# A change to a kernel

A Trainium2 kernel in raw Bass. Each change is traced through the code before it is run; then its result is given, and at the end why.

## The inputs

The reference program's inputs, by name, type and shape:

~~~text
x: float32 [32, 64, 256]
cond_64: float32 [32, 64]
mask_BxS_bf1: bool [32, 64]
L0_cond_g_norm: float32 [256]
L0_cond_Wq: float32 [256, 1024]
L0_cond_Wkv: float32 [256, 128]
L0_cond_q_scale: float32 [64]
L0_cond_k_scale: float32 [64]
L0_cond_null_attn_bias: float32 [16]
L0_cond_w0: float32 [1, 256]
L0_cond_b0: float32 [256]
L0_cond_g0: float32 [256]
L0_cond_w1: float32 [256, 256]
L0_cond_b1: float32 [256]
L0_cond_g1: float32 [256]
L0_cond_w2: float32 [256, 16]
L0_cond_b2: float32 [16]
L0_cond_Wout: float32 [1024, 256]
L0_cond_g_out: float32 [256]
L0_attn_Wq: float32 [256, 256]
L0_attn_Wk: float32 [256, 256]
L0_attn_Wv: float32 [256, 256]
L0_attn_Wo: float32 [256, 256]
L0_attn_decay_logit: float32 []
L0_attn_out_scale: float32 []
L0_cond2_wt: float32 [8, 256]
L0_cond2_wg: float32 [8, 64]
L0_cond2_w_gate: float32 [8, 256, 128]
L0_cond2_w_up: float32 [8, 256, 128]
L0_cond2_w_down: float32 [8, 128, 256]
L0_cond2_sw_gate: float32 [256, 256]
L0_cond2_sw_up: float32 [256, 256]
L0_cond2_sw_down: float32 [256, 256]
L0_ffn_W1: float32 [256, 1024]
L0_ffn_b1: float32 [1024]
L0_ffn_W2: float32 [1024, 256]
L0_ffn_b2: float32 [256]
~~~

## The kernel

This version passes the check below. Parts that the changes do not touch are left out, as marked.

~~~python
import concourse.bass as bass
from concourse import mybir
from contextlib import ExitStack
F32 = mybir.dt.float32
F32R = mybir.dt.float32r
U32 = mybir.dt.uint32
U8 = mybir.dt.uint8
ALU = mybir.AluOpType
ACT = mybir.ActivationFunctionType
AX_X = mybir.AxisListType.X
P = 128
B, S, D = 32, 64, 256
T = B * S
NT = T // P
KD = D // P
H, DH = 16, 64
HP = H // 2
NK = S + 1
QKV = H * DH + 2 * DH
NB3 = 3
# ... lines 21 to 23 left out
E, M = 8, 128
NS = 2
U = NS + E
# ... lines 27 to 32 left out
BIG = 1.5e38
EPS = 1e-5
BANK = 512
def adaln_attention_ffn(nc, a, out):
    ctx = ExitStack()
    with ctx:
        def sb(name, shape, dt=F32, scope=ctx):
            return scope.enter_context(nc.sbuf_tensor(name, shape, dt))
        xs = sb("xs", [P, NT, D])
        ident = sb("ident", [P, P])
        wu_h = sb("wu_h", [P, U, 3 * D], F32R)
        wt_h = sb("wt_h", [P, KD, P], F32R)
        wt_l = sb("wt_l", [P, KD, P], F32R)
        wgT = sb("wgT", [DH, P])
        condT = sb("condT", [DH, B])
        sel = sb("sel", [2 * E, E, P], F32R)
        iota_e = sb("iota_e", [P, E])
        b1c = sb("b1c", [P, FB])
# ... lines 51 to 60 stand in the diff
            def s1(name, shape, dt=F32):
                return sb(name, shape, dt, first)
            stage = s1("stage", [P, 3 * D])
            wqkv_h = s1("wqkv_h", [P, KD, QKV], F32R)
            wqkv_l = s1("wqkv_l", [P, KD, QKV], F32R)
            wout_h = s1("wout_h", [P, HP, D], F32R)
            wout_l = s1("wout_l", [P, HP, D], F32R)
            mqk = s1("mqk", [P, KD, D])
            wvo_h = s1("wvo_h", [P, KD, D], F32R)
            wvo_l = s1("wvo_l", [P, KD, D], F32R)
            nvw = s1("nvw", [H, D])
            nvsel = s1("nvsel", [P, HP, H])
            bias = s1("bias", [P, H, NK])
            biasm = s1("biasm", [P, H, NK])
            mneg = s1("mneg", [P, NT, NK])
            decay = s1("decay", [P, P])
            colsc = s1("colsc", [P, 32])
            ones = s1("ones", [P, 1])
            half = s1("half", [P, H + 1])
            st6 = s1("st6", [P, 2, 6])
            mv = s1("mv", [P, 2, 2])
            ve1 = s1("ve1", [P, 1])
            ve2 = s1("ve2", [P, 1])
            rs1 = s1("rs1", [P, 1])
# ... lines 85 to 96 left out
            kblk = s1("kblk", [P, 2, 2 * NK])
            vblk_h = s1("vblk_h", [P, 2, 2, P], F32R)
            vblk_l = s1("vblk_l", [P, 2, 2, P], F32R)
            sim = s1("sim", [P, H, NK])
# ... lines 101 to 112 left out
            with ExitStack() as early2:
                def s2(name, shape, dt=F32):
                    return sb(name, shape, dt, early2)
                rows = s2("rows", [DH, 5, D])
                h0 = s2("h0", [DH, D])
# ... lines 118 to 120 left out
                b2h = s2("b2h", [DH, H])
                relp = s2("relp", [DH, H])
                relT = s2("relT", [H, 2 * DH])
                goutr = s2("goutr", [P, D])
                wvo_f = s2("wvo_f", [P, KD, D])
                wt_raw = s2("wt_raw", [P, KD, P])
                nkB = s2("nkB", [P, DH])
# ... lines 128 to 134 stand in the diff
            oT_l = s1("oT_l", [P, HP, P], F32R)
        w1_h = sb("w1_h", [P, KD, INTER], F32R)
        w1_l = sb("w1_l", [P, KD, INTER], F32R)
# ... lines 138 to 142 left out
        x1T_h = sb("x1T_h", [P, KD, GT], F32R)
# ... lines 144 to 168 left out
        yT_h = sb("yT_h", [P, KD, GT], F32R)
        yT_l = sb("yT_l", [P, KD, GT], F32R)
        obuf = sb("obuf", [P, TG, D])
# ... lines 172 to 179 stand in the diff
                    st1 mv1 ln1_ve ln1_rs xn xnT xnT_h xnT_l qkv sq ss ss_c rn qn kn2 v_h
                    kT_t kT kblk vblk qT_t qT sim_t biasm sim mx simc pe den rden pr
                    pT_t pT_h pT_l pnT_t pnT av_t oT_h oT_l wo_t st2 mv2 ln2_ve ln2_rs zn
# ... lines 183 to 186 left out
        def wait(e, name, count):
            if not isinstance(count, int) or count > 0:
                e.wait_ge(sems[name], count)
        def settle(e):
            e.memset(carrier[:, :], 0.0)
        def dma_wait(e, name, n):
            e.wait_ge(sems[name], 16 * n)
        def done(ins, name):
            ins.then_inc(sems[name], 1)
        def load(e, dst, src, name):
            e.dma_start(dst, src).then_inc(sems[name], 16)
        def chain(e, own):
            counts = {}
            def link(ins, name=own):
                counts[name] = counts.get(name, 0) + 1
# ... lines 202 to 218 stand in the diff
                for half_step in range(2):
                    body(2 * r + (STEADY0 + half_step), (STEADY0 + half_step) % 2, lambda off: True, (r + (STEADY0 - SPLIT0) // 2, half_step))
            for i in range(STEADY0 + 2 * PAIRS, LAST_I + 1):
                edge(i)
        def groups(e, body):
            body(0, True)
# ... lines 225 to 229 left out
        def at_tile(t3, i):
            if isinstance(i, int):
                return t3[:, i, :]
            return t3[:, bass.ds(i, 1), :].rearrange("p o d -> p (o d)")
        def split_passes(e, dst, stat, mov, start, stop, **kw):
            e.matmul(dst, stat[0], mov[0], start=start, stop=False, **kw)
            e.matmul(dst, stat[0], mov[1], start=False, stop=False, **kw)
# ... lines 237 to 243 stand in the diff
            if u >= 2:
                wait(e, "down_t", n - 1)
            wait(e, "f2_c", 2 * g)
            done(e.activation(hh[:, par, :], hw[:, par, :], ACT.Copy), "hh")
        block = ctx.enter_context(nc.Block())
        @block.sync
        def _(e):
            x_v = a["x"].rearrange("(t two) s d -> (two s) t d", two=2)
            def kp(name):
# ... lines 253 to 274 stand in the diff
                for k in range(KD):
                    load(e, wt_raw[:, k, 0:E], a["m_wt"][:, k * P:(k + 1) * P].rearrange("e p -> p e"), "ld_late")
                load(e, wgT[:, 0:E], a["m_wg"].rearrange("e g -> g e"), "ld_late")
                load(e, condT[:, :], a["cond"].rearrange("b g -> g b"), "ld_late")
                load(e, b1c[:, :], a["f_b1"].rearrange("(j p) -> p j", p=P), "ld_late")
            load(e, b2r[:, :], row("f_b2", P), "ld_late")
            wait(e, "v_rel", 1)
# ... lines 282 to 284 left out
            dma_wait(e, "st_rel", 1)
# ... lines 286 to 298 left out
            for u in range(NS):
                wait(e, "unit", u)
                load_unit(gate_s, up_s, down_s, bass.ds(u, 1))
            with e.Fori(0, E) as x:
                wait(e, "unit", x + NS)
                load_unit(gate_e, up_e, down_e, bass.ds(x, 1))
            wait(e, "x1", NT)
            wait(e, "unit", U)
# ... lines 307 to 315 left out
            dma_wait(e, "st_out", G)
        @block.gpsimd
        def _(e):
            link = chain(e, "pc")
            def diagonal(t, pattern, base, cm):
                return e.affine_select(out=t, in_=t, compare_op=ALU.not_equal, fill=1.0, base=base,
                                       pattern=pattern, channel_multiplier=cm)
# ... lines 323 to 391 stand in the diff
                    done(e.tensor_tensor(at_tile(wu_h, u), stage[:, :], ones[:, :].to_broadcast([P, 3 * D]), ALU.mult), "unit_h")
# ... lines 393 to 406 stand in the diff
                        last = e.tensor_tensor(kblk[head, :, r * NK:r * NK + S], kT[head, :].rearrange("p (b s) -> p b s", b=2),
                                               colsc[head, KQS:KQS + 1].rearrange("p (o s) -> p o s", o=1).to_broadcast([DH, 2, S]), ALU.mult)
                    done(last, "kblk")
                    wait(e, "kblk", i + 1)
                if live(-2):
# ... lines 412 to 424 stand in the diff
                    done(e.tensor_tensor(rn[:, :], sc[:, :], half[:, :], ALU.pow), "rn")
                if live(2):
                    wait(e, "ln1_ve", i + 3)
                    wait(e, "xn", i + 2)
                    done(e.tensor_tensor(rs1[:, :], ve1[:, :], half[:, 0:1], ALU.pow), "ln1_rs")
                if live(0):
                    wait(e, "rden", i + 1)
                    wait(e, "pnT_t", i)
                    for lo, n, dst in ((0, S, pr[:, 0:H * S]), (S, 1, pr[:, H * S:H * NK])):
# ... lines 434 to 442 stand in the diff
                                     .to_broadcast([P, TG, D]), ALU.add), "xb")
                for u in range(U):
                    wait(e, "hh", U * g + u + 1)
                    done(e.tensor_tensor(hl[:, u % 2, :], hw[:, u % 2, :], hh[:, u % 2, :].bitcast(F32), ALU.subtract), "hl")
                for j in range(FB):
                    wait(e, "fh", FB * g + j + 1)
                    done(e.tensor_tensor(hl[:, j % 2, :], hw[:, j % 2, :], hh[:, j % 2, :].bitcast(F32), ALU.subtract), "fl")
            groups(e, group)
# ... lines 451 to 477 stand in the diff
                    for c in range(2):
                        wait(e, "qT_t", 2 * i + c + 1)
                        done(e.activation(qT[:, 4 * c:4 * c + 4, :], bank[4 + c][:, :].rearrange("p (b t) -> p b t", b=4), ACT.Copy), "qT")
                if live(1):
                    wait(e, "xnT", i + 2)
                    wait(e, "qkv", NB3 * (i + 1))
# ... lines 484 to 496 left out
                def squares(c):
                    if c == 0:
                        wait(e, "ss", i + 1)
                    wait(e, "qkv", NB3 * (i + 1) + c + 1)
# ... lines 501 to 521 left out
                if live(1):
                    wait(e, "av_t", 2 * i)
                    wait(e, "qkv", NB3 * (i + 2))
                    for b, r in ((0, 0), (0, 1), (1, 0), (1, 1)):
                        last = e.activation(vblk_h[r * DH:(r + 1) * DH, 1 - par, b, r * DH:(r + 1) * DH],
                                            bank[NB3][b * S:(b + 1) * S, QB - DH:QB], ACT.Copy)
                    done(last, "v_h")
# ... lines 529 to 538 stand in the diff
            def x_upper(g, k):
                wait(e, "up_t", U * g)
                wait(e, "x1T_t", KD * g + k + 1)
                done(e.activation(x1T_h[:, k, :], bank[4 + k][:, :], ACT.Copy), "x1T_h")
# ... lines 543 to 545 left out
            def router_weights(g):
                wait(e, "wT_t", g + 1)
                wait(e, "wb_t", E * g)
# ... lines 549 to 553 left out
            def group(g, more):
# ... lines 555 to 567 left out
                for k in range(KD):
                    wait(e, "down_t", U * g + U)
                    done(e.activation(yT_h[:, k, :], bank[k][:, :], ACT.Copy), "yT_h")
                for j in range(FB):
                    wait(e, "fr", FB * g + j + 1)
                    wait(e, "down_t", U * g + U)
# ... lines 574 to 581 left out
        @block.vector
        def _(e):
# ... lines 584 to 648 stand in the diff
                settle(e)
                done(e.bn_aggr(mv[:, n, :], st6[:, n, :]), m)
                wait(e, m, t + 1)
                wait(e, rs_taken, t)
                done(e.tensor_scalar(ve[:, :], mv[:, n, 1:2], EPS, None, ALU.add), ve_ready)
            def body(i, par, live, part):
                if live(0):
                    wait(e, "kT_t", i + 1)
                    wait(e, "kblk", i)
# ... lines 658 to 672 left out
                if live(0):
                    wait(e, "biasm", i + 1)
                    wait(e, "pe", i)
                    for c in range(NB3):
                        n = min(QH, H - QH * c)
                        wait(e, "sim_t", NB3 * i + c + 1)
                        done(e.tensor_tensor(sim[:, QH * c:QH * c + n, :], bank[1 + c][:, 0:n * NK].rearrange("p (h k) -> p h k", k=NK),
                                               biasm[:, QH * c:QH * c + n, :], ALU.add), "sim")
                    wait(e, "sim", NB3 * (i + 1))
# ... lines 682 to 694 left out
                if live(1):
                    wait(e, "sq", NB3 * (i + 2))
# ... lines 697 to 714 left out
                if live(2):
                    if isinstance(i, int) and i + 2 < 4:
                        dma_wait(e, "ld_x0", 1)
                    elif isinstance(i, int):
                        dma_wait(e, "ld_x1", 1)
                    wait(e, "xn", i + 2)
                    layer_norm_stats(at_tile(xs, i + 2), 0, i + 2, "st1", "mv1", "ln1_ve", ve1, "ln1_rs")
                if live(1):
# ... lines 723 to 734 left out
                    for b, r in ((0, 0), (0, 1), (1, 0), (1, 1)):
                        at_b = (slice(r * DH, (r + 1) * DH), 1 - par, b, slice(r * DH, (r + 1) * DH))
                        last = e.tensor_tensor(vblk_l[at_b], bank[NB3][b * S:(b + 1) * S, QB - DH:QB], vblk_h[at_b].bitcast(F32), ALU.subtract)
                    done(last, "vblk")
                if live(2):
# ... lines 740 to 748 stand in the diff
                subtract(pick(w1_l, w2_l), fstage[:, c, :], pick(w1_h, w2_h), "f_l")
            def tokens(g):
                wait(e, "x1T_t", KD * g)
                done(e.tensor_copy(xg[:, :, :], xs[:, span(g * TG, TG), :]), "xg")
# ... lines 753 to 809 left out
            def group(g, more):
                def unit(u):
                    n = U * g + u
                    par = u % 2
# ... lines 814 to 825 left out
                    else:
                        done(e.tensor_tensor(hu[:, :], lk[:, :], bank[6 + par][:, :], ALU.mult), "hu")
                        wait(e, "hu", E * g + u - NS + 1)
                        wait(e, "wb_t", E * g + u - NS + 1)
# ... lines 830 to 844 left out
                for j in range(FB):
# ... lines 846 to 848 left out
                    else:
                        wait(e, "hl", U * g + U)
# ... lines 851 to 854 left out
                wait(e, "st_out", 16 * g)
# ... lines 856 to 861 left out
        def _(e):
            wait(e, "p_const", 1)
            dma_wait(e, "ld_mlp", 8)
            for n in range(2):
                wait(e, "a_sil", n + 1)
                for k in range(KD):
                    last = e.transpose(bank[0][:, k * DH:(k + 1) * DH], h1[:, k * P:(k + 1) * P], ident[0:DH, 0:DH])
                done(last, "t_hT")
                wait(e, "v_hT", n + 1)
                for k in range(KD):
                    last = e.matmul(bank[7][0:DH, 0:(D, H)[n]], hT[:, k, :], (raw_w1, w2p)[n][:, k, :], start=k == 0, stop=k == KD - 1)
# ... lines 873 to 901 stand in the diff
                    wait(e, "pnT", i - 1)
                    for c in range(HP):
                        split_passes(e, bank[6][:, 0:D], (oT_h[:, c, :], oT_l[:, c, :]), (wout_h[:, c, :], wout_l[:, c, :]), c == 0, False)
                    done(e.matmul(bank[6][:, 0:D], pnT[:, :], nvw[:, :], start=False, stop=True), "wo_t")
# ... lines 906 to 923 left out
                if live(-3):
                    wait(e, "uT", i - 2)
                    wait(e, "oT_l", 2 * (i - 1) if live(-2) else 2 * NT)
# ... lines 927 to 929 left out
                if live(0):
                    wait(e, "kblk", i + 1)
# ... lines 932 to 944 left out
                if live(-1):
                    wait(e, "pr", i)
                    wait(e, "qT", 2 * (i + 1) if live(0) else 2 * NT)
                    wait(e, "xnT_l", i + 2 if live(1) else NT)
# ... lines 949 to 954 left out
                if live(1):
                    wait(e, "xnT_l", i + 2)
                    for c in range(NB3):
                        wait(e, "sim", NB3 * i + c + 1)
# ... lines 959 to 971 left out
                if live(-2):
                    wait(e, "zn", i - 1)
                    wait(e, "pnT", i if live(-1) else NT)
                    wait(e, "xnT_l", i + 2 if live(1) else NT)
# ... lines 976 to 978 left out
                if live(-3):
                    wait(e, "rT_l", i - 2)
                    wait(e, "pT_l", 2 * i if live(-1) else 2 * NT)
                    for k in range(KD):
                        last = split_passes(e, bank[4][:, 0:D], (rT_h[:, k, :], rT_l[:, k, :]), (wvo_h[:, k, :], wvo_l[:, k, :]), k == 0, k == KD - 1)
                    done(last, "vo_t")
                if live(-2):
                    wait(e, "znT", i - 1)
                    wait(e, "pT_l", 2 * i if live(-1) else 2 * NT)
                    for j in range(KD):
# ... lines 989 to 1002 stand in the diff
            def x_transpose(g):
                wait(e, "xg", g + 1)
                wait(e, "gs", U * g)
# ... lines 1006 to 1015 left out
            def logits_transpose(g):
                wait(e, "lgT", g + 1)
                wait(e, "hw", U * g)
# ... lines 1019 to 1028 left out
                logits(0, k)
            logits_transpose(0)
            def group(g, more):
# ... lines 1032 to 1037 stand in the diff
                        wait(e, "gs", n - 1)
                    for o, name, b in ((0, "gate_t", 4), (D, "up_t", 6)):
                        if b == 6:
                            if u < 2:
                                wait(e, "obuf", 2 * (g - 1) + par + 1)
                            elif u - 2 < NS:
                                wait(e, "hw", n - 1)
                            else:
                                wait(e, "hu", E * g + u - 2 - NS + 1)
# ... lines 1047 to 1050 left out
                def down(u):
                    wait(e, "hl", U * g + u + 1)
# ... lines 1053 to 1058 left out
                def spread(u):
                    wait(e, "wT", g + 1)
                    wait(e, "hw", U * g + u)
# ... lines 1062 to 1138 left out
~~~

## The check

Each version is built for the chip and then run in the instruction-level simulator with its race detector on. The run must end, and the outputs must be finite and agree with the reference within bounds. A version can fail by a data race, a semaphore race, a deadlock, NaN or inf, wrong values, a read of memory that it has not written, or a refusal by the build. The simulator fills memory that was never written with NaN and refuses most reads of bytes that still belong to an earlier tile.

## Change 1, to the kernel above

~~~diff
--- before.py
+++ after.py
@@ -51,10 +51,10 @@
         b2r = sb("b2r", [P, D])
         carrier = sb("carrier", [P, 1])
         with ExitStack() as early:
+            raw_w1 = sb("raw_w1", [P, KD, D], scope=early)
             raw_qkv = sb("raw_qkv", [P, KD, QKV], scope=early)
             raw_out = sb("raw_out", [P, HP, D], scope=early)
             raw_att = sb("raw_att", [P, 4, KD, D], scope=early)
-            raw_w1 = sb("raw_w1", [P, KD, D], scope=early)
             woT = sb("woT", [P, KD, D], scope=early)
         wu_l = sb("wu_l", [P, U, 3 * D], F32R)
         with ExitStack() as first:
@@ -128,7 +128,7 @@
                 nksq = s2("nksq", [P, DH])
                 nullb = s2("nullb", [P, H])
                 mask_u = s2("mask_u", [P, NT, S], U8)
-                zeros = s2("zeros", [P, 2 * P])
+                zeros = s2("zeros", [P, 2, 2, P])
             pT_h = s1("pT_h", [P, HP, P], F32R)
             pT_l = s1("pT_l", [P, HP, P], F32R)
             oT_h = s1("oT_h", [P, HP, P], F32R)
@@ -172,8 +172,8 @@
         bank = [ctx.enter_context(nc.psum_tensor(f"bank{i}", [P, BANK], F32)) for i in range(8)]
         rel_dram = nc.dram_tensor("rel_scratch", (H, S, S), F32, kind="Internal")
         sems = {}
-        for n in """ld_x0 ld_x1 ld_qkv ld_out ld_att ld_mlp ld_cols ld_mask ld_null ld_late st_rel ld_bias ld_u ld_f st_out
-                    pc vc ac p_const p_nrn p_ln p_dec p_nkk p_bias p_mneg p_sel v_nss v_nkk v_ln v_hn v_hT v_rel
+        for n in """ld_x0 ld_x1 ld_gn ld_qkv ld_out ld_att ld_mlp ld_cols ld_mask ld_null ld_late st_rel ld_bias ld_u ld_f st_out
+                    pc vc ac p_const p_selr p_nrn p_ln p_dec p_nkk p_nvsel v_sel v_zero v_nss v_nkk v_ln v_hn v_hT v_rel
                     v_exp v_rawqkv v_wout v_mqk v_wvof v_wvo v_neglog v_ln_in v_lnd v_lin
                     a_sil a_qkvh a_wouth a_wvoh a_e1 a_e2 a_decay a_nvw a_wth v_wtl
                     t_hT t_mlp t_woT t_mqk t_vo t_nvw t_rel v_woT unit_h unit
@@ -202,17 +202,19 @@
                 done(ins, name)
                 e.wait_ge(sems[name], counts[name])
             return link
-        GN, GO, KSC, QSC, DLG, OSC, NKC, NSS, NRN, KQS, LNV, LNR, POS, GOS, NKK, NX, MXN, ABX, EXA, LNA, LND, EX1 = (
-            0, 2, 4, 5, 6, 7, 8, 9, 10, 11, 12, 13, 14, 15, 17, 18, 19, 20, 21, 22, 23, 24)
+        GN, GO, KSC, QSC, DLG, OSC, NKC, NSS, NRN, KQS, LNV, LNR, POS, GOS, NKK, NX, MXN, ABX, EXA, LNA, LND, EX1, NVC = (
+            0, 2, 4, 5, 6, 7, 8, 9, 10, 11, 12, 13, 14, 15, 17, 18, 19, 20, 21, 22, 23, 24, 25)
         def col(c, n=P):
             return colsc[0:n, c:c + 1]
         FIRST_I, LAST_I = -2, NT + 2
         STEADY0, STEADY1 = 4, NT - 3
         PAIRS = (STEADY1 - STEADY0 + 1) // 2
-        SPLIT0 = 2
-        def pipeline(e, body):
+        SPLIT0 = 0
+        def pipeline(e, body, after={}):
             def edge(i):
-                body(i, i % 2, lambda off: 0 <= i + off < NT, divmod(i - SPLIT0, 2) if SPLIT0 <= i < SPLIT0 + 2 * E else None)
+                body(i, i % 2, lambda off: 0 <= i + off < NT, divmod(i - SPLIT0, 2) if i >= SPLIT0 else None)
+                if i in after:
+                    after[i]()
             for i in range(FIRST_I, STEADY0):
                 edge(i)
             with e.Fori(0, PAIRS) as r:
@@ -237,7 +239,7 @@
             return e.matmul(dst, stat[1], mov[0], start=False, stop=stop, **kw)
         RV_EXP = 3
         RV_PER_GROUP = RV_EXP + 14
-        DENSE_AT = (3, 5, 7, 9)
+        DENSE_AT = (2, 4, 6, 8)
         def round_unit(e, g, u):
             n, par = U * g + u, u % 2
             wait(e, "hw", n + 1)
@@ -253,22 +255,37 @@
                 return a[name].rearrange("(k p) n -> p k n", p=P)
             def row(name, n):
                 return a[name].rearrange("(o d) -> o d", o=1).to_broadcast([n, a[name].shape[0]])
-            load(e, xs[:, 0:4, :], x_v[:, 0:4, :], "ld_x0")
-            load(e, raw_qkv[:, :, 0:H * DH], kp("c_Wq"), "ld_qkv")
-            load(e, raw_qkv[:, :, H * DH:QKV], kp("c_Wkv"), "ld_qkv")
+            def column(c, src, lo=0, n=P, name="ld_cols"):
+                load(e, colsc[lo:lo + n, c:c + 1], src, name)
+            with nc.allow_non_contiguous_dma(reason="small columns"):
+                load(e, colsc[:, GN:GN + KD], a["c_g_norm"].rearrange("(k p) -> p k", p=P), "ld_gn")
             load(e, rows[:, 0, :], a["c_w0"].to_broadcast([DH, D]), "ld_mlp")
             for n, name in enumerate(("c_b0", "c_g0", "c_b1", "c_g1")):
                 load(e, rows[:, 1 + n, :], row(name, DH), "ld_mlp")
             load(e, raw_w1[:, :, :], kp("c_w1"), "ld_mlp")
             load(e, w2p[:, :, :], kp("c_w2"), "ld_mlp")
             load(e, b2h[:, :], row("c_b2", DH), "ld_mlp")
+            load(e, xs[:, 0:4, :], x_v[:, 0:4, :], "ld_x0")
+            load(e, raw_qkv[:, :, 0:H * DH], kp("c_Wq"), "ld_qkv")
+            load(e, raw_qkv[:, :, H * DH:QKV], kp("c_Wkv"), "ld_qkv")
             mask_v = a["mask"].rearrange("(t two) s -> two t s", two=2)
             for b in range(2):
                 load(e, mask_u[b * S:(b + 1) * S, :, :], mask_v[b:b + 1, :, :].to_broadcast([S, NT, S]), "ld_mask")
-            load(e, raw_out[:, :, :], kp("c_Wout"), "ld_out")
+            with nc.allow_non_contiguous_dma(reason="small columns"):
+                load(e, colsc[:, GO:GO + KD], a["c_g_out"].rearrange("(k p) -> p k", p=P), "ld_cols")
+                for lo in (0, DH):
+                    column(KSC, a["c_k_scale"].rearrange("(p o) -> p o", o=1), lo, DH)
+                    column(QSC, a["c_q_scale"].rearrange("(p o) -> p o", o=1), lo, DH)
+                    column(NKC, a["cond"][0:1, :].rearrange("o p -> p o"), lo, DH)
+                    column(NVC, a["cond"][1:2, :].rearrange("o p -> p o"), lo, DH)
+                column(DLG, a["t_decay"].to_broadcast([P, 1]))
+                column(OSC, a["t_oscale"].to_broadcast([P, 1]))
+                load(e, nkB[:, :], a["cond"][0:1, :].to_broadcast([P, DH]), "ld_null")
+                load(e, nullb[:, :], a["c_nullb"].rearrange("(o h) -> o h", o=1).to_broadcast([P, H]), "ld_null")
             for n, name in enumerate(("t_Wq", "t_Wk", "t_Wv", "t_Wo")):
                 load(e, raw_att[:, n, :, :], kp(name), "ld_att")
             load(e, goutr[:, :], row("c_g_out", P), "ld_att")
+            load(e, raw_out[:, :, :], kp("c_Wout"), "ld_out")
             load(e, xs[:, 4:NT, :], x_v[:, 4:NT, :], "ld_x1")
             wait(e, "p_const", 1)
             with nc.allow_non_contiguous_dma(reason="small transposed tables"):
@@ -323,69 +340,61 @@
             link(e.memset(ident[:, :], 0.0))
             link(diagonal(ident[:, :], [[-1, P]], 0, 1))
             link(e.memset(half[:, :], -0.5))
+            link(e.iota(col(POS, DH), pattern=[[0, 1]], base=S - 1, channel_multiplier=-1, allow_small_or_imprecise_dtypes=True))
+            link(e.memset(zeros[:, :, :, :], 0.0))
+            selr = sim[0:2 * E, :, :].rearrange("p h k -> p (h k)")[:, 0:E * P].rearrange("p (e c) -> p e c", e=E)
+            link(e.memset(selr, 0.0))
+            link(diagonal(selr, [[-1, E], [0, P]], 0, 1))
+            link(diagonal(selr, [[-1, E], [0, P]], -E, 1), "p_selr")
             link(e.memset(ones[:, :], 1.0))
             link(e.memset(kblk[:, :, :], 0.0))
-            link(e.memset(zeros[:, :], 0.0))
-            for t in (vblk_h, vblk_l):
-                for par in range(2):
-                    link(e.tensor_copy(t[:, par, :, :], zeros[:, :].rearrange("p (b c) -> p b c", b=2)))
-            link(e.memset(nvsel[:, :, :], 0.0))
             link(e.memset(wt_raw[:, :, :], 0.0))
             link(e.memset(wgT[:, :], 0.0))
             link(e.memset(relT[:, :], -BIG))
-            link(e.iota(col(POS, DH), pattern=[[0, 1]], base=S - 1, channel_multiplier=-1, allow_small_or_imprecise_dtypes=True))
             link(e.iota(decay[:, :], pattern=[[-1, P]], base=-1, channel_multiplier=1, allow_small_or_imprecise_dtypes=True))
             link(e.iota(iota_e[:, :], pattern=[[1, E]], base=0, channel_multiplier=0, allow_small_or_imprecise_dtypes=True))
-            link(e.memset(mneg[:, :, :], 0.0), "p_const")
-            with nc.allow_non_contiguous_dma(reason="small columns"):
-                def column(c, src, lo=0, n=P):
-                    load(e, colsc[lo:lo + n, c:c + 1], src, "ld_cols")
-                def vec(name):
-                    return a[name].rearrange("(p o) -> p o", o=1)
-                for k in range(KD):
-                    column(GN + k, vec("c_g_norm")[k * P:(k + 1) * P, :])
-                    column(GO + k, vec("c_g_out")[k * P:(k + 1) * P, :])
-                for lo in (0, DH):
-                    column(KSC, vec("c_k_scale"), lo, DH)
-                    column(QSC, vec("c_q_scale"), lo, DH)
-                    column(NKC, a["cond"][0:1, :].rearrange("o p -> p o"), lo, DH)
-                column(DLG, a["t_decay"].to_broadcast([P, 1]))
-                column(OSC, a["t_oscale"].to_broadcast([P, 1]))
-                for h in range(H):
-                    lo = (h % 2) * DH
-                    load(e, nvsel[lo:lo + DH, h // 2, h:h + 1], a["cond"][1:2, :].rearrange("o p -> p o"), "ld_null")
-                load(e, nkB[:, :], a["cond"][0:1, :].to_broadcast([P, DH]), "ld_null")
-                load(e, nullb[:, :], a["c_nullb"].rearrange("(o h) -> o h", o=1).to_broadcast([P, H]), "ld_null")
-            wait(e, "v_nss", 1)
-            link(e.tensor_tensor(col(NRN), col(NSS), half[:, 0:1], ALU.pow), "p_nrn")
-            for n in range(2):
+            link(e.memset(mneg[:, :, S:NK], 0.0), "p_const")
+            def position_norm(n):
                 wait(e, "v_ln", n + 1)
                 link(e.tensor_tensor(col(LNR, DH), col(LNV, DH), half[0:DH, 0:1], ALU.pow), "p_ln")
-            dma_wait(e, "ld_mask", 2)
-            link(e.tensor_scalar(mneg[:, :, 0:S], mask_u[:, :, :], -1.0, BIG, ALU.add, ALU.mult))
-            dma_wait(e, "ld_null", H + 2)
-            link(e.tensor_copy(bias[:, :, S:NK], nullb[:, :].rearrange("p (h o) -> p h o", o=1)))
-            wait(e, "a_decay", 1)
-            link(e.affine_select(out=decay[:, :], in_=decay[:, :], compare_op=ALU.is_gt, fill=0.0, base=0,
-                                 pattern=[[-1, P]], channel_multiplier=1))
-            link(e.memset(decay[S:P, 0:S], 0.0), "p_dec")
-            selr = biasm[0:2 * E, :, :].rearrange("p h k -> p (h k)")[:, 0:E * P].rearrange("p (e c) -> p e c", e=E)
-            link(e.memset(selr, 0.0))
-            link(diagonal(selr, [[-1, E], [0, P]], 0, 1))
-            link(diagonal(selr, [[-1, E], [0, P]], -E, 1))
-            link(e.tensor_copy(sel[:, :, :], selr), "p_sel")
-            wait(e, "v_nkk", 1)
-            for b in range(2):
+            def after_norm0():
+                position_norm(1)
+                dma_wait(e, "ld_mask", 2)
+                link(e.tensor_scalar(mneg[:, :, 0:S], mask_u[:, :, :], -1.0, BIG, ALU.add, ALU.mult))
+                link(e.memset(nvsel[:, :, :], 0.0))
                 for r in range(2):
-                    last = e.tensor_copy(kblk[r * DH:(r + 1) * DH, b, r * NK + S:r * NK + S + 1],
-                                         colsc[r * DH:(r + 1) * DH, NKK:NKK + 1])
-            link(last, "p_nkk")
-            dma_wait(e, "ld_bias", 2)
-            wait(e, "t_nvw", 1)
-            wait(e, "t_vo", 1)
-            wait(e, "t_mlp", 2)
-            wait(e, "v_wout", 1)
-            wait(e, "v_rawqkv", 2 * KD)
+                    link(diagonal(nvsel[r * DH:(r + 1) * DH, :, :], [[-2, HP], [1, H]], -r, 0))
+                dma_wait(e, "ld_cols", 11)
+                link(e.tensor_tensor(nvsel[:, :, :], nvsel[:, :, :],
+                                     colsc[:, NVC:NVC + 1].rearrange("p (o s) -> p o s", o=1).to_broadcast([P, HP, H]), ALU.mult), "p_nvsel")
+                dma_wait(e, "ld_null", 2)
+                link(e.tensor_copy(bias[:, :, S:NK], nullb[:, :].rearrange("p (h o) -> p h o", o=1)))
+            def after_first_projection():
+                wait(e, "v_nss", 1)
+                link(e.tensor_tensor(col(NRN), col(NSS), half[:, 0:1], ALU.pow), "p_nrn")
+                wait(e, "v_nkk", 1)
+                for r in range(2):
+                    for b in range(2):
+                        last = e.tensor_copy(kblk[r * DH:(r + 1) * DH, b, r * NK + S:r * NK + S + 1],
+                                             colsc[r * DH:(r + 1) * DH, NKK:NKK + 1])
+                link(last, "p_nkk")
+                dma_wait(e, "ld_bias", 2)
+                mask_bias(0)
+            def after_first_scores():
+                wait(e, "a_decay", 1)
+                link(e.affine_select(out=decay[:, :], in_=decay[:, :], compare_op=ALU.is_gt, fill=0.0, base=0,
+                                     pattern=[[-1, P]], channel_multiplier=1))
+                link(e.memset(decay[S:P, 0:S], 0.0), "p_dec")
+                wait(e, "t_nvw", 1)
+                wait(e, "t_vo", 1)
+                wait(e, "t_mlp", 2)
+                wait(e, "v_wout", 1)
+                wait(e, "v_rawqkv", 2 * KD)
+            def mask_bias(i):
+                wait(e, "sim", NB3 * i)
+                done(e.tensor_tensor(biasm[:, :, :], bias[:, :, :],
+                                     (mneg[:, i:i + 1, :] if isinstance(i, int) else mneg[:, bass.ds(i, 1), :])
+                                     .to_broadcast([P, H, NK]), ALU.add), "biasm")
             def split_unit(u, part):
                 if part == 0:
                     e.wait_ge(sems["ld_u"], 48 * (u + 1))
@@ -393,14 +402,13 @@
                 else:
                     wait(e, "unit_h", u + 1)
                     done(e.tensor_tensor(at_tile(wu_l, u), stage[:, :], at_tile(wu_h, u).bitcast(F32), ALU.subtract), "unit")
-            for u in range(NS):
-                split_unit(u, 0)
-                split_unit(u, 1)
+            position_norm(0)
             def body(i, par, live, part):
                 if live(0):
                     wait(e, "kT", i + 1)
                     wait(e, "sim_t", NB3 * i)
                     wait(e, "rn", i + 1)
+                    wait(e, "biasm", i + 1)
                     wait(e, "pr", i)
                     for r in range(2):
                         head = slice(r * DH, (r + 1) * DH)
@@ -412,13 +420,10 @@
                     wait(e, "ln2_ve", i - 1)
                     wait(e, "zn", i - 2)
                     done(e.tensor_tensor(rs2[:, :], ve2[:, :], half[:, 0:1], ALU.pow), "ln2_rs")
-                if live(1):
-                    wait(e, "sim", NB3 * (i + 1))
-                    done(e.tensor_tensor(biasm[:, :, :], bias[:, :, :],
-                                         (mneg[:, i + 1:i + 2, :] if isinstance(i, int) else mneg[:, bass.ds(i + 1, 1), :])
-                                         .to_broadcast([P, H, NK]), ALU.add), "biasm")
+                if live(1) and live(0):
+                    mask_bias(i + 1)
                 if part is not None:
-                    split_unit(part[0] + NS, part[1])
+                    split_unit(*part)
                 if live(1):
                     wait(e, "ss_c", i + 2)
                     wait(e, "qn", i + 1)
@@ -434,9 +439,9 @@
                         last = e.tensor_tensor(dst.rearrange("p (h k) -> p h k", h=H), pe[:, :, lo:lo + n],
                                                rden[:, :].rearrange("p (h o) -> p h o", o=1).to_broadcast([P, H, n]), ALU.mult)
                     done(last, "pr")
-            pipeline(e, body)
+            pipeline(e, body, {-2: after_norm0, -1: after_first_projection, 0: after_first_scores})
+            split_unit(U - 1, 1)
             wait(e, "x1", NT)
-            wait(e, "unit", U)
             def group(g, more):
                 wait(e, "obuf", 2 * g)
                 done(e.tensor_tensor(xb[:, :, :], xs[:, span(g * TG, TG), :], b2r[:, :].rearrange("p (o d) -> p o d", o=1)
@@ -451,27 +456,30 @@
         @block.scalar
         def _(e):
             link = chain(e, "ac")
-            wait(e, "v_ln_in", 1)
-            link(e.activation(col(EXA), col(ABX), ACT.Exp, scale=-1.0), "a_e1")
-            wait(e, "v_neglog", 1)
-            link(e.activation(col(LNA), col(EX1), ACT.Ln), "a_e2")
-            wait(e, "v_lnd", 1)
-            link(e.activation(decay[:, :], decay[:, :], ACT.Exp, scale=col(LND)), "a_decay")
-            for n in range(2):
+            def silu(n):
                 wait(e, "v_hn", n + 1)
                 link(e.activation(h1[:, :], h0[:, :], ACT.Silu), "a_sil")
-                if n == 0:
-                    for k in range(KD):
-                        wait(e, "v_rawqkv", k + 1)
-                        link(e.activation(wqkv_h[:, k, :], raw_qkv[:, k, :], ACT.Copy), "a_qkvh")
-                    dma_wait(e, "ld_out", 1)
-                    link(e.activation(wout_h[:, :, :], raw_out[:, :, :], ACT.Copy), "a_wouth")
-            wait(e, "v_wvof", 1)
-            link(e.activation(wvo_h[:, :, :], wvo_f[:, :, :], ACT.Copy), "a_wvoh")
-            wait(e, "t_nvw", 1)
-            link(e.activation(nvw[:, :], bank[6][0:H, 0:D], ACT.Copy), "a_nvw")
-            dma_wait(e, "ld_late", KD + 4)
-            link(e.activation(wt_h[:, :, :], wt_raw[:, :, :], ACT.Copy), "a_wth")
+            silu(0)
+            for k in range(KD):
+                wait(e, "v_rawqkv", k + 1)
+                link(e.activation(wqkv_h[:, k, :], raw_qkv[:, k, :], ACT.Copy), "a_qkvh")
+            silu(1)
+            def after_first_projection():
+                wait(e, "v_ln_in", 1)
+                link(e.activation(col(EXA), col(ABX), ACT.Exp, scale=-1.0), "a_e1")
+                wait(e, "v_neglog", 1)
+                link(e.activation(col(LNA), col(EX1), ACT.Ln), "a_e2")
+                wait(e, "v_lnd", 1)
+                link(e.activation(decay[:, :], decay[:, :], ACT.Exp, scale=col(LND)), "a_decay")
+                dma_wait(e, "ld_out", 1)
+                link(e.activation(wout_h[:, :, :], raw_out[:, :, :], ACT.Copy), "a_wouth")
+            def after_first_scores():
+                wait(e, "v_wvof", 1)
+                link(e.activation(wvo_h[:, :, :], wvo_f[:, :, :], ACT.Copy), "a_wvoh")
+                wait(e, "t_nvw", 1)
+                link(e.activation(nvw[:, :], bank[7][0:H, 0:D], ACT.Copy), "a_nvw")
+                dma_wait(e, "ld_late", KD + 4)
+                link(e.activation(wt_h[:, :, :], wt_raw[:, :, :], ACT.Copy), "a_wth")
             def body(i, par, live, part):
                 if live(0):
                     wait(e, "sim_t", NB3 * i)
@@ -529,10 +537,10 @@
                 if live(-2):
                     wait(e, "uT_t", i - 1)
                     done(e.activation(uT[:, :, :], bank[5][:, 0:D].rearrange("p (k t) -> p k t", k=KD), ACT.Copy), "uT")
-            pipeline(e, body)
+            pipeline(e, body, {-1: after_first_projection, 0: after_first_scores})
             wait(e, "x1", NT)
-            wait(e, "unit", U)
             def split_dense(c):
+                wait(e, "unit", U)
                 dma_wait(e, "ld_f", 4)
                 dst = w1_h[:, c, :] if c < KD else w2_h[:, (c - KD) * 4:(c - KD) * 4 + 4, :].rearrange("p k n -> p (k n)")
                 done(e.activation(dst, fstage[:, c, :], ACT.Copy), "f_h")
@@ -584,65 +592,74 @@
             link = chain(e, "vc")
             def subtract(dst, full, upper, name):
                 done(e.tensor_tensor(dst, full, upper.bitcast(F32), ALU.subtract), name)
-            dma_wait(e, "ld_cols", 2 * KD + 8)
-            wait(e, "pc", 1)
             wait(e, "p_const", 1)
-            link(e.tensor_scalar(col(KQS), col(KSC), col(QSC), 8.0, ALU.mult, ALU.mult))
-            for k in range(KD):
-                link(e.tensor_tensor(col(GOS + k), col(GO + k), col(OSC), ALU.mult))
-            link(e.tensor_scalar(col(NX), col(DLG), -1.0, None, ALU.mult))
-            link(e.tensor_scalar(col(MXN), col(NX), 0.0, None, ALU.max))
-            link(e.tensor_tensor(col(ABX), col(NX), col(DLG), ALU.max), "v_ln_in")
-            wait(e, "a_e1", 1)
-            link(e.tensor_scalar(col(EX1), col(EXA), 1.0, None, ALU.add), "v_neglog")
-            link(e.tensor_scalar(decay[:, :], decay[:, :], 0.0, None, ALU.max))
-            wait(e, "a_e2", 1)
-            link(e.tensor_tensor(col(LND), col(LNA), col(MXN), ALU.add))
-            link(e.tensor_scalar(col(LND), col(LND), -1.0, None, ALU.mult), "v_lnd")
-            dma_wait(e, "ld_null", H + 2)
-            link(e.tensor_tensor(nksq[:, :], nkB[:, :], nkB[:, :], ALU.mult))
-            link(e.reduce_sum(col(NSS), nksq[:, :], AX_X))
-            link(e.tensor_scalar(col(NSS), col(NSS), 1e-24, None, ALU.max), "v_nss")
-            wait(e, "p_nrn", 1)
-            link(e.tensor_scalar(col(NKK), col(NKC), col(NRN), col(KQS), ALU.mult, ALU.mult), "v_nkk")
-            dma_wait(e, "ld_qkv", 2)
-            for k in range(KD):
-                link(e.tensor_scalar(raw_qkv[:, k, :], raw_qkv[:, k, :], col(GN + k), None, ALU.mult), "v_rawqkv")
-            dma_wait(e, "ld_mlp", 8)
-            link(e.scalar_tensor_tensor(h0[:, :], rows[:, 0, :], col(POS, DH), rows[:, 1, :], ALU.mult, ALU.add))
-            for n in range(2):
-                link(e.bn_stats(st6[0:DH, n, :], h0[:, :]))
-                link(e.bn_aggr(mv[0:DH, n, :], st6[0:DH, n, :]))
-                link(e.tensor_scalar(col(LNV, DH), mv[0:DH, n, 1:2], EPS, None, ALU.add), "v_ln")
+            for n, t in enumerate((vblk_h, vblk_l)):
+                link(e.tensor_copy(t[:, :, :, :], zeros[:, :, :, :]), "v_zero")
+            link(e.tensor_copy(sel[:, :, :], sim[0:2 * E, :, :].rearrange("p h k -> p (h k)")[:, 0:E * P].rearrange("p (e c) -> p e c", e=E)), "v_sel")
+            def position_norm(n):
+                link(e.bn_stats(st6[0:DH, 1, :], h0[:, :]))
+                link(e.bn_aggr(mv[0:DH, 1, :], st6[0:DH, 1, :]))
+                link(e.tensor_scalar(col(LNV, DH), mv[0:DH, 1, 1:2], EPS, None, ALU.add), "v_ln")
                 wait(e, "p_ln", n + 1)
-                link(e.tensor_scalar(h0[:, :], h0[:, :], mv[0:DH, n, 0:1], col(LNR, DH), ALU.subtract, ALU.mult))
+                link(e.tensor_scalar(h0[:, :], h0[:, :], mv[0:DH, 1, 0:1], col(LNR, DH), ALU.subtract, ALU.mult))
                 link(e.tensor_tensor(h0[:, :], h0[:, :], rows[:, 2 + 2 * n, :], ALU.mult), "v_hn")
+            def position_transposed(n):
                 wait(e, "t_hT", n + 1)
                 link(e.tensor_copy(hT[:, :, :], bank[0][:, 0:2 * DH].rearrange("p (k t) -> p k t", k=KD)), "v_hT")
                 wait(e, "t_mlp", n + 1)
-                if n == 0:
-                    link(e.tensor_tensor(h0[:, :], bank[7][0:DH, 0:D], rows[:, 3, :], ALU.add), "v_lin")
-                else:
-                    link(e.tensor_tensor(relp[:, :], bank[7][0:DH, 0:H], b2h[:, :], ALU.add), "v_lin")
-            wait(e, "t_rel", 1)
-            link(e.tensor_copy(relT[:, 0:DH], bank[0][0:H, 0:DH]), "v_rel")
-            for k in range(KD):
-                wait(e, "a_qkvh", k + 1)
-                link(e.tensor_tensor(wqkv_l[:, k, :], raw_qkv[:, k, :], wqkv_h[:, k, :].bitcast(F32), ALU.subtract), "v_rawqkv")
-            wait(e, "a_wouth", 1)
-            link(e.tensor_tensor(wout_l[:, :, :], raw_out[:, :, :], wout_h[:, :, :].bitcast(F32), ALU.subtract), "v_wout")
-            wait(e, "t_woT", 1)
-            link(e.tensor_copy(woT[:, :, :], bank[5][:, :].rearrange("p (k n) -> p k n", k=KD)), "v_woT")
-            wait(e, "t_mqk", 1)
-            for k in range(KD):
-                link(e.scalar_tensor_tensor(mqk[:, k, :], bank[1 + k][:, 0:D], col(GO + k), goutr[:, :], ALU.mult, ALU.mult), "v_mqk")
-            wait(e, "t_vo", 1)
-            link(e.tensor_scalar(wvo_f[:, 0, :], bank[3][:, 0:D], col(GOS), None, ALU.mult))
-            link(e.tensor_scalar(wvo_f[:, 1, :], bank[4][:, 0:D], col(GOS + 1), None, ALU.mult), "v_wvof")
-            wait(e, "a_wvoh", 1)
-            link(e.tensor_tensor(wvo_l[:, :, :], wvo_f[:, :, :], wvo_h[:, :, :].bitcast(F32), ALU.subtract), "v_wvo")
-            wait(e, "a_wth", 1)
-            link(e.tensor_tensor(wt_l[:, :, :], wt_raw[:, :, :], wt_h[:, :, :].bitcast(F32), ALU.subtract), "v_wtl")
+            dma_wait(e, "ld_mlp", 8)
+            link(e.scalar_tensor_tensor(h0[:, :], rows[:, 0, :], col(POS, DH), rows[:, 1, :], ALU.mult, ALU.add))
+            position_norm(0)
+            def after_norm0():
+                dma_wait(e, "ld_gn", 1)
+                dma_wait(e, "ld_qkv", 2)
+                for k in range(KD):
+                    link(e.tensor_scalar(raw_qkv[:, k, :], raw_qkv[:, k, :], col(GN + k), None, ALU.mult), "v_rawqkv")
+                position_transposed(0)
+                link(e.tensor_tensor(h0[:, :], bank[7][0:DH, 0:D], rows[:, 3, :], ALU.add), "v_lin")
+                position_norm(1)
+                for k in range(KD):
+                    wait(e, "a_qkvh", k + 1)
+                    link(e.tensor_tensor(wqkv_l[:, k, :], raw_qkv[:, k, :], wqkv_h[:, k, :].bitcast(F32), ALU.subtract), "v_rawqkv")
+                position_transposed(1)
+                link(e.tensor_tensor(relp[:, :], bank[7][0:DH, 0:H], b2h[:, :], ALU.add), "v_lin")
+                wait(e, "t_rel", 1)
+                link(e.tensor_copy(relT[:, 0:DH], bank[0][0:H, 0:DH]), "v_rel")
+            def after_first_projection():
+                dma_wait(e, "ld_cols", 11)
+                link(e.tensor_scalar(col(KQS), col(KSC), col(QSC), 8.0, ALU.mult, ALU.mult))
+                link(e.tensor_scalar(col(NX), col(DLG), -1.0, None, ALU.mult))
+                link(e.tensor_tensor(col(ABX), col(NX), col(DLG), ALU.max), "v_ln_in")
+                dma_wait(e, "ld_null", 2)
+                link(e.tensor_tensor(nksq[:, :], nkB[:, :], nkB[:, :], ALU.mult))
+                link(e.reduce_sum(col(NSS), nksq[:, :], AX_X))
+                link(e.tensor_scalar(col(NSS), col(NSS), 1e-24, None, ALU.max), "v_nss")
+                wait(e, "t_woT", 1)
+                link(e.tensor_copy(woT[:, :, :], bank[6][:, :].rearrange("p (k n) -> p k n", k=KD)), "v_woT")
+                wait(e, "a_e1", 1)
+                link(e.tensor_scalar(col(EX1), col(EXA), 1.0, None, ALU.add), "v_neglog")
+                wait(e, "p_nrn", 1)
+                link(e.tensor_scalar(col(NKK), col(NKC), col(NRN), col(KQS), ALU.mult, ALU.mult), "v_nkk")
+                link(e.tensor_scalar(decay[:, :], decay[:, :], 0.0, None, ALU.max))
+                link(e.tensor_scalar(col(MXN), col(NX), 0.0, None, ALU.max))
+                wait(e, "a_e2", 1)
+                link(e.tensor_tensor(col(LND), col(LNA), col(MXN), ALU.add))
+                link(e.tensor_scalar(col(LND), col(LND), -1.0, None, ALU.mult), "v_lnd")
+                wait(e, "t_mqk", 1)
+                for k in range(KD):
+                    link(e.scalar_tensor_tensor(mqk[:, k, :], bank[7][:, k * D:(k + 1) * D], col(GO + k), goutr[:, :], ALU.mult, ALU.mult), "v_mqk")
+            def after_first_scores():
+                for k in range(KD):
+                    link(e.tensor_tensor(col(GOS + k), col(GO + k), col(OSC), ALU.mult))
+                wait(e, "t_vo", 1)
+                link(e.tensor_scalar(wvo_f[:, 0, :], bank[6][:, 0:D], col(GOS), None, ALU.mult))
+                link(e.tensor_scalar(wvo_f[:, 1, :], bank[6][:, D:2 * D], col(GOS + 1), None, ALU.mult), "v_wvof")
+                wait(e, "a_wouth", 1)
+                link(e.tensor_tensor(wout_l[:, :, :], raw_out[:, :, :], wout_h[:, :, :].bitcast(F32), ALU.subtract), "v_wout")
+                wait(e, "a_wvoh", 1)
+                link(e.tensor_tensor(wvo_l[:, :, :], wvo_f[:, :, :], wvo_h[:, :, :].bitcast(F32), ALU.subtract), "v_wvo")
+                wait(e, "a_wth", 1)
+                link(e.tensor_tensor(wt_l[:, :, :], wt_raw[:, :, :], wt_h[:, :, :].bitcast(F32), ALU.subtract), "v_wtl")
             def layer_norm_stats(src, n, t, st, m, ve_ready, ve, rs_taken):
                 done(e.bn_stats(st6[:, n, :], src), st)
                 wait(e, st, t + 1)
@@ -740,9 +757,8 @@
                     wait(e, "ln1_rs", i + 3)
                     wait(e, "xnT", i + 2)
                     done(e.tensor_scalar(xn[:, :], at_tile(xs, i + 2), mv[:, 0, 0:1], rs1[:, 0:1], ALU.subtract, ALU.mult), "xn")
-            pipeline(e, body)
+            pipeline(e, body, {-2: after_norm0, -1: after_first_projection, 0: after_first_scores})
             wait(e, "x1", NT)
-            wait(e, "unit", U)
             def split_dense(c):
                 wait(e, "f_h", c + 1)
                 pick = (lambda w1, w2: w1[:, c, :] if c < KD else w2[:, (c - KD) * 4:(c - KD) * 4 + 4, :].rearrange("p k n -> p (k n)"))
@@ -873,29 +889,34 @@
                 done(last, "t_mlp")
             wait(e, "v_lin", 2)
             done(e.transpose(bank[0][0:H, 0:DH], relp[:, :], ident[0:DH, 0:DH]), "t_rel")
-            dma_wait(e, "ld_att", 5)
-            for k in range(KD):
-                for j in range(KD):
-                    last = e.transpose(bank[5][:, k * D + j * P:k * D + (j + 1) * P], raw_att[:, 3, j, k * P:(k + 1) * P], ident[:, :])
-            done(last, "t_woT")
-            for i in range(KD):
+            def after_first_projection():
+                dma_wait(e, "ld_att", 5)
                 for k in range(KD):
-                    last = e.matmul(bank[1 + i][:, 0:D], raw_att[:, 0, k, i * P:(i + 1) * P], raw_att[:, 1, k, :], start=k == 0, stop=k == KD - 1)
-            done(last, "t_mqk")
-            wait(e, "v_woT", 1)
-            for i in range(KD):
-                for k in range(KD):
-                    last = e.matmul(bank[3 + i][:, 0:D], raw_att[:, 2, k, i * P:(i + 1) * P], woT[:, k, :], start=k == 0, stop=k == KD - 1)
-            done(last, "t_vo")
-            dma_wait(e, "ld_null", H + 2)
-            dma_wait(e, "ld_out", 1)
-            for c in range(HP):
-                last = e.matmul(bank[6][0:H, 0:D], nvsel[:, c, :], raw_out[:, c, :], start=c == 0, stop=c == HP - 1)
-            done(last, "t_nvw")
-            wait(e, "v_wvof", 1)
-            wait(e, "v_mqk", KD)
-            wait(e, "a_nvw", 1)
-            wait(e, "v_rel", 1)
+                    for j in range(KD):
+                        last = e.transpose(bank[6][:, k * D + j * P:k * D + (j + 1) * P], raw_att[:, 3, j, k * P:(k + 1) * P], ident[:, :])
+                done(last, "t_woT")
+                for i in range(KD):
+                    for k in range(KD):
+                        last = e.matmul(bank[7][:, i * D:(i + 1) * D], raw_att[:, 0, k, i * P:(i + 1) * P], raw_att[:, 1, k, :], start=k == 0, stop=k == KD - 1)
+                done(last, "t_mqk")
+                wait(e, "p_nkk", 1)
+            def after_first_scores():
+                wait(e, "v_woT", 1)
+                for i in range(KD):
+                    for k in range(KD):
+                        last = e.matmul(bank[6][:, i * D:(i + 1) * D], raw_att[:, 2, k, i * P:(i + 1) * P], woT[:, k, :], start=k == 0, stop=k == KD - 1)
+                done(last, "t_vo")
+                wait(e, "p_nvsel", 1)
+                wait(e, "v_mqk", KD)
+                dma_wait(e, "ld_out", 1)
+                for c in range(HP):
+                    last = e.matmul(bank[7][0:H, 0:D], nvsel[:, c, :], raw_out[:, c, :], start=c == 0, stop=c == HP - 1)
+                done(last, "t_nvw")
+                wait(e, "a_nvw", 1)
+                wait(e, "v_wvo", 1)
+                wait(e, "v_wout", 1)
+                wait(e, "v_wtl", 1)
+                wait(e, "p_dec", 1)
             def body(i, par, live, part):
                 if live(-2):
                     wait(e, "oT_l", 2 * (i - 1))
@@ -989,14 +1010,9 @@
                         for k in range(KD):
                             last = e.matmul(bank[5][:, j * P:(j + 1) * P], mqk[:, k, j * P:(j + 1) * P], znT[:, k, :], start=k == 0, stop=k == KD - 1)
                     done(last, "uT_t")
-            wait(e, "v_wvo", 1)
-            wait(e, "v_wout", 1)
-            wait(e, "p_dec", 1)
-            wait(e, "p_nkk", 1)
-            pipeline(e, body)
-            wait(e, "unit", U)
-            wait(e, "p_sel", 1)
-            wait(e, "v_wtl", 1)
+            wait(e, "v_rawqkv", 2 * KD)
+            wait(e, "v_rel", 1)
+            pipeline(e, body, {-1: after_first_projection, 0: after_first_scores})
             wait(e, "x1", NT)
             def x_parts(k):
                 return x1T_h[:, k, :], x1T_l[:, k, :]
@@ -1032,6 +1048,8 @@
                 def gate_up(u):
                     n = U * g + u
                     par = u % 2
+                    if isinstance(g, int) and g == 0:
+                        wait(e, "unit", u + 1)
                     if u < 2:
                         wait(e, "fr", FB * g)
                     else:
~~~

### Trace

1. Hunks in order.
 - raw_w1 becomes the first tensor of `early`; wu_l later overlays that scope.
 - zeros grows from 1024 to 2048 bytes per partition, the last tensor of early2.
 - Semaphores: ld_gn, p_selr, p_nvsel, v_sel, v_zero come; p_bias, p_mneg, p_sel go. Column NVC=25.
 - SPLIT0 is 0, `pipeline` takes `after`, DENSE_AT is (2,4,6,8).
 - Sync: loads reordered, column loads moved here.
 - Pool: shorter preamble, selr placed in sim, hooks, `mask_bias`, unit splits from i=0.
 - ACT: silu(0), wqkv, silu(1), hooks; the unit wait moves into split_dense.
 - Vector: vblk zeroing, sel copy, hooks; position norm uses st6/mv slot 1.
 - PE: setup in hooks on banks 6 and 7; unit wait per gate_up.

2. DMA counts. ld_cols: GO 1, four columns twice 8, DLG and OSC 2: 11, matching `dma_wait(e, "ld_cols", 11)`. ld_null: nkB, nullb: 2. ld_gn: 1. ld_mlp: 1+4+1+1+1 = 8. ld_late: KD wt_raw loads plus wgT, condT, b1c, b2r = KD+4. Every wait on these takes the full total, as the Trainium skill's DMA page demands, since intermediate values do not tell which bytes landed.

3. Pipeline parts. NT=16, so i runs -2..18, PAIRS=5, Fori covers i=4..13. Edge i=0 gives (0,0), i=1 (0,1), i=3 (1,1); Fori r=0 gives (0+2, half), i=4 (2,0); r=4 gives (6,0),(6,1); i=14 gives (7,0); i=18 gives (9,0). `split_unit(U - 1, 1)` then does (9,1). All ten units are split once. The hook keys -2, -1, 0 lie in the unrolled head, so the counts inside `link` stay static.

4. Does wu_l overwrite live early data? wu_l unit u is 3072 bytes; unit 0 covers raw_w1 (0–2047) and the head of raw_qkv. The first write to wu_l is part (0,1) at i=1, after Pool's after_first_scores, which waits t_nvw (raw_out), t_vo (woT, and raw_att through PE order), t_mlp 2 (raw_w1), v_wout (raw_out) and v_rawqkv 4 (raw_qkv). ACT's reads precede v_wout and v_rawqkv 3..4. Part (0,0) at i=0 writes only wu_h, outside the scope. Every reader has a wait.

5. Does pT/oT overwrite early2 data read late? wvo_f and wt_raw are now read after i=0. PE's after_first_scores waits a_nvw, v_wvo, v_wout, v_wtl, p_dec before body(1), and the transposes of pr that lead to pT_h come in `if live(-1)`, first at i=1. relT goes to DRAM; st_rel precedes ld_bias, which Pool awaits before mask_bias(0), upstream of sim. mask_u and nullb are read before that too; goutr is behind v_mqk, zeros behind v_zero. Ordered.

6. Does zeros cost space? The printed early2 tensors come to about 14.5 KB with the new zeros, and lines 118 to 120 are left out. pT_h, pT_l, oT_h, oT_l take 4×4096 = 16384 in the same place. Growth is at most 1 KiB, and with h1, hT and w2p of the evident sizes early2 is near 16.2 KB, still under. No space total can be formed from the printed lines.

7. New operands. selr takes 1024 of sim's 1040 elements on 16 partitions. Vector copies it to sel after p_const, which follows p_selr in Pool's linked chain. sim is first overwritten by vector itself, after v_sel is awaited. nvsel: value -r-2c+h is zero at h=2c+r, the old (h//2, h) placement, then multiplied by NVC on both halves. The zeros copy has shape [P,2,2,P] on both sides. All Pool operands are SBUF. ACT's first vblk_h write follows `wait(e, "v_hn", n + 1)`, past v_zero on vector.

8. PE no longer waits p_sel. Is sel ordered? v_sel completes before vector's v_lin, v_rel and so on, and PE waits v_rel. The order is transitive.

9. Start-up by hand. Pool issues p_ln 1, then body(-2) needs ln1_ve 1. Vector gives v_ln 1, v_hn 1, body(-2) with ln1_ve 1, waits ln1_rs 1 from Pool, writes xn. after_norm0: v_rawqkv 1,2; ACT after silu(0) gives a_qkvh 1,2. Vector waits t_hT 1, t_mlp 1, then v_lin 1, v_ln 2; Pool's after_norm0 starts with position_norm(1) and answers p_ln 2. v_hn 2 reaches ACT's silu(1), then t_hT 2, t_mlp 2, v_lin 2, t_rel, v_rel. PE enters the pipeline after v_rawqkv 4 and v_rel. No cycle.

10. Hook at -1. Vector: v_ln_in, v_nss, then t_woT; PE needs only ld_att 5 for it. a_e1, then p_nrn, which Pool gives from v_nss; v_nkk; a_e2; v_lnd; t_mqk. PE waits p_nkk, which needs v_nkk, which precedes vector's t_mqk wait. ACT gives a_e1, a_e2 in the matching order. Pool's mask_bias(0) waits ld_bias, which needs only v_rel.

11. Body(0) and its hook. Pool waits biasm 1 (from mask_bias(0)), writes kblk, then mask_bias(1) waits sim 3, served by vector after PE's sim_t, once kblk is 1. At i=-1 `live(1) and live(0)` is false, so there is no double; at i=14 mask_bias(15) gives count 16, and i=15 skips. split_unit(0,0) needs ld_u 48 from sync, past ld_bias. After i=0: t_vo, v_wvof, a_wvoh, t_nvw, a_nvw, a_wth, v_wtl; p_nvsel and a_wouth came earlier. No engine awaits something behind its own wait.

12. PSUM. t_woT in bank 6 is read for v_woT, and t_vo rewrites it after `wait(e, "v_woT", 1)`. t_mqk in bank 7 is read by v_mqk; t_nvw waits that. a_nvw and v_wvo end both banks before body(1). The two column groups in bank 7 run one after another, so a start bit that clears the bank's `has_written` bits, as the Trainium skill's PSUM page describes, hurts no open sum. Question: does body(-1) or body(0) use bank 6 or 7? The printed lines put wo_t in bank 6 at live(-2), sim and qkv in 1–3, qT in 4 and 5. The banks of kT_t, xnT and av_t are in lines left out; no conflict is printed.

13. Slot 1 of st6/mv: position norms finish in after_norm0, and ln1 statistics use slot 0, so interleaving with tile 0 is harmless.

14. Removed unit waits. After `first`, w1_h takes its start: w2_h's 4×256 slice per chunk implies INTER=1024, so w1_h is 8192 bytes and covers stage's 3072. w1_h is written only in split_dense, behind `wait(e, "unit", U)`. Vector's w1_l waits f_h. PE reads wu behind `wait(e, "unit", u + 1)` in group 0. Sync's later loads keep `wait(e, "unit", U)`. Pool reaches unit 10 before its groups without needing ACT or PE groups, so ACT waiting at u=2 ends.

15. Weighing. No fault found. The riskiest new access is wu_l over the early tensors, closed by Pool's `wait(e, "v_rawqkv", 2 * KD)` group, and next the use of bank 7 around body(0), whose neighbours are partly unseen. The forecast is that the version should pass, with a PSUM race as the main remaining doubt.

Verdict before the run: it passes the check (chance of passing: 78 in 100).

### Result

The version failed with a data race.

~~~text
RaceCondition: Single-core race (core 0)
WRITE(x1T_h) without proper synchronization with prior op READ(ones) which is Pool instruction #183, but this WRITE is only synchronized with Pool instructions through #181.
Prior Instruction I-490 :  PL TensorTensor wait:S[s_ld_u]>=480 out=[dt.float32r@wu_h_set+6912:[[7680, 128], [1, 768]]] in=[dt.float32@stage_set:[[768, 128], [1, 768]], dt.float32@ones_set:[[1, 128], [0, 768]]] op=AluOpType.mult  update:S[s_unit_h]++1
Current Instruction I-1111 : ACT Activation wait:S[s_x1T_t]>=1 out=[dt.float32r@x1T_h_set:[[1024, 128], [1, 512]]] in=[dt.float32@bank4_set:[[512, 128], [1, 512]], 0, 1, 0] func=ActivationFunctionType.Copy  update:S[s_x1T_h]++1
~~~

## Trying a fix

The message pairs Pool #183, I-490, which reads `ones`, with the ACT write of `x1T_h` in I-1111. Pool is ordered only through #181. I-490 waits `ld_u` for 480 = 48 * 10, so it is `split_unit(9, 0)`, run at i=18. The tensor `x1T_h` comes after scope `first`, over `ones`. `x_upper(0, 0)` waits `x1`, then `x1T_t`, and neither needs the last unit split. The deleted ACT `wait(e, "unit", U)` had supplied that order; change 1 moved it into `split_dense`, too late. Step 14 checked `stage` under `w1_h` but missed `ones`. ACT must await that read: `unit_h` at U is its completion, so the subtraction need not be awaited. Stage's likely overlay, `w1_h`, keeps its wait; no other late Pool read of `first` is printed.

~~~diff
--- before.py
+++ after.py
@@ -540,4 +540,5 @@
             pipeline(e, body, {-1: after_first_projection, 0: after_first_scores})
             wait(e, "x1", NT)
+            wait(e, "unit_h", U)
             def split_dense(c):
                 wait(e, "unit", U)
~~~

I-490 raises `unit_h` to its tenth and last count, so ACT cannot reach any `x_upper` before `ones` has been read. Pool reaches that count from `ld_u` and earlier unit splits, without needing ACT's groups, so no cycle appears. No space or bank changes. The remaining risk is a second overlay by vector, whose own `unit` wait also went, over `stage`; the sizes point to `w1_h` there. Unprinted PSUM uses weigh less. Chance of passing: 83 in 100.

The patched version passed the check.

The pass confirms that the added ACT wait orders the write the message named; the patched version was not run on a chip. It cures the fault: `unit_h` at `U` means the last multiply has read `ones`. It gives up any overlap of ACT's group work with that read. The try's "no other late Pool read of `first` is printed" is false: at i = 17 `ln2_rs` reads `half`, though upstream of `x1`.

## Why change 1 failed

A write to reused bytes must be ordered after the last read of their earlier tensor; the message reports a write that was not. Before the change, ACT's wait for all `U` units gave that order, because each `unit` count follows the completion of the same unit's multiply. PE's wait for all `U` units, which the change dropped from before its group work, gave it as well, through `x1T_t`; the lines that raise `x1T_t` are left out. On a chip the fault can show: the Trainium skill's architecture page calls unsynced concurrent access to the same memory a real hazard, and the upper part of unit 9's weights, `wu_h`, could be multiplied by activations (not run).

The trace in hindsight. Step 14 went wrong. It took up the removed unit waits, but of the multiply's inputs it placed only `stage`: "covers stage's 3072". `split_unit` part 0 has a second SBUF input, `ones[:, :].to_broadcast([P, 3 * D])`, which was never given a last reader. Of ACT's writes after `x1`, only those in `split_dense` were checked against the moved wait.

The print showed `ones = s1("ones", [P, 1])` in `first`, `x1T_h` allocated after that scope, and a last multiply that step 3 had itself left to i = 18 as (9,0). The exact overlap needs allocations that are not printed; the missing order did not.

Step 15 then put the main remaining doubt on a PSUM race, while the race was in SBUF. Of the deciding steps, 3 holds on recount.

To carry over. When a wait that closes a scope's reuse is moved later or dropped, list every operand of the instructions it covered, small constants included, and check each write to later tensors in that space that now comes before the wait.
